# A change to a kernel

A Trainium2 kernel in Tile for eight cores. Each change is traced through the code before it is run; then its result is given, and at the end why.

## The inputs

From the reference program:

~~~python
kernel_name = 'mk_adj_preln_d1_adj_r2_c908dc'
_drawn_inputs = setup_float32
def setup_float32(seed: int=0):
    np.random.seed(seed)
    _w = jnp.asarray
    def _rec_inputs():
        import jax
        import jax.numpy as jnp
        _gk = jax.random.key(0)
        x = -8.776e-05 + 1 * jax.random.normal(jax.random.fold_in(_gk, 1), (10000, 128), jnp.float32)
        _a = jax.random.bernoulli(jax.random.fold_in(_gk, 2), 0.0002, (10000, 10000))
        _a = jnp.logical_or(_a, jnp.eye(10000, dtype=bool))
        _af = _a.astype(jnp.float32)
        _af = _af * jax.random.uniform(jax.random.fold_in(_gk, 3), (10000, 10000), jnp.float32, 0.05, 1)
        adj = _af
        return (x, adj)
    x, adj = _rec_inputs()
    def _L0_gnn_setup():
        import jax, jax.numpy as jnp
        import numpy as np
        N_USER = 10000
        N_ITEM = 10000
        HID = 128
        key = jax.random.key(0)
        k1, k2, k3, k4, k5, k6, k7 = jax.random.split(key, 7)
        scale = 1.0 / np.sqrt(HID)
        return {'user_feat': jax.random.normal(k1, (N_USER, HID), dtype=jnp.float32), 'item_feat': jax.random.normal(k2, (N_ITEM, HID), dtype=jnp.float32), 'adj': jax.random.uniform(k3, (N_USER, N_ITEM), dtype=jnp.float32), 'W_item': jax.random.uniform(k4, (HID, HID), dtype=jnp.float32, minval=-scale, maxval=scale), 'b_item': jax.random.uniform(k5, (HID,), dtype=jnp.float32, minval=-scale, maxval=scale), 'W_user': jax.random.uniform(k6, (HID, HID), dtype=jnp.float32, minval=-scale, maxval=scale), 'b_user': jax.random.uniform(k7, (HID,), dtype=jnp.float32, minval=-scale, maxval=scale)}
    _L0_gnn_all = _L0_gnn_setup()
    _L0_gnn_in = {k: v for k, v in _L0_gnn_all.items() if k in ('item_feat', 'W_item', 'b_item', 'W_user', 'b_user')}
    del _L0_gnn_all
    return {'x': x, 'adj': adj, 'L0_gnn_item_feat': _L0_gnn_in['item_feat'], 'L0_gnn_W_item': _L0_gnn_in['W_item'], 'L0_gnn_b_item': _L0_gnn_in['b_item'], 'L0_gnn_W_user': _L0_gnn_in['W_user'], 'L0_gnn_b_user': _L0_gnn_in['b_user']}
def setup_float32(seed=0):
    import zlib
    import numpy as np
    out = dict(_drawn_inputs(seed))
    spreads = {}
    factors = {}
    for name, (base, spread) in spreads.items():
        noise = np.random.default_rng([zlib.crc32(name.encode()), seed]).standard_normal(out[name].shape)
        drawn = base * np.exp(spread * noise) if base else spread * noise
        out[name] = jnp.asarray(drawn.astype(out[name].dtype))
    for name, factor in factors.items():
        out[name] = (out[name] * factor).astype(out[name].dtype)
    return out
def setup_inputs():
    return {k: jnp.asarray(v).astype(jnp.bfloat16) for k, v in setup_float32(0).items()}
~~~

## The kernel

This version passes the check below.

~~~python
from concourse import bass, mybir, masks
from concourse.libnrt import CoreAddress, get_dma_mask_from_physical
from concourse.replica_groups import logical_to_physical_core_id
BF = mybir.dt.bfloat16
F32 = mybir.dt.float32
U32 = mybir.dt.uint32
AF = mybir.ActivationFunctionType
OP = mybir.AluOpType
E = mybir.EngineType
GROUP = [list(range(8))]
P = 128
R = 1250
NT = 10
NNAT = 8
LAST_SPLIT = [(20, 30), (30, 36), (36, 40)]
def input_shard_spec():
    rows = (("core_a", "core_b", "hbm"), None)
    return {"adj": rows, "x": rows, "L0_gnn_item_feat": (("core_b", "hbm"), None)}
def peer(arm, rank):
    phys = logical_to_physical_core_id(arm.logical - arm.logical % 8 + rank, arm.node_id_4)
    to = CoreAddress.from_physical(phys)
    same = phys == arm.pa.phys
    return to, (0xFFFF if same else get_dma_mask_from_physical(arm.pa.phys, phys))
def kernel(tc, ins, outs):
    nc = tc.nc
    adj, x, out = ins["adj"], ins["x"], outs[0]
    feat = ins["L0_gnn_item_feat"]
    pid = nc.scalar.partition_id()
    with (
        tc.sbuf_pool(name="const", bufs=1) as cp,
        tc.sbuf_pool(name="tr", bufs=6) as trp,
        tc.psum_pool(name="ps", bufs=2) as psp,
        tc.psum_pool(name="pso", bufs=4) as pso,
        tc.manual_schedule(engines={E.SP, E.DVE, E.Activation, E.PE}),
    ):
        fl = cp.tile([P, 10, 2 * P], BF, name="fl")
        wi = cp.tile([P, P], BF, name="wi")
        wu = cp.tile([P, P], BF, name="wu")
        bias = cp.tile([P, 2, P], BF, name="bias")
        ident = cp.tile([P, P], BF, name="ident")
        ones = cp.tile([P, P], BF, name="ones")
        eps = cp.tile([P, 1], F32, name="eps")
        xs = cp.tile([P, NT, P], BF, name="xs")
        nat = [cp.tile([P, 4, 1280], BF, name=f"nat{i}") for i in range(NNAT)]
        nc.sync.dma_start(out=wi[:], in_=ins["L0_gnn_W_item"][:, :])
        nc.sync.dma_start(out=fl[:, 0:9, :], in_=feat[0:2304, :].rearrange("(q p e) f -> p q (e f)", p=P, e=2))
        masks.make_identity(nc, ident[:])
        nc.vector.memset(fl[96:128, 9, :], 0.0)
        nc.vector.memset(bias[:], 0.0)
        nc.vector.memset(ones[:], 0.0)
        nc.vector.memset(ones[0:1, :], 1.0)
        nc.vector.memset(eps[:], 1e-5)
        nc.vector.memset(xs[:, 8:10, :], 0.0)
        nc.sync.dma_start(out=fl[0:98, 9, :], in_=feat[2304:2500, :].rearrange("(p e) f -> p (e f)", e=2))
        nc.scalar.dma_start(out=bias[0:1, 0, :], in_=ins["L0_gnn_b_item"][:].rearrange("(o f) -> o f", o=1))
        nc.scalar.dma_start(out=bias[0:1, 1, :], in_=ins["L0_gnn_b_user"][:].rearrange("(o f) -> o f", o=1))
        nc.scalar.dma_start(out=wu[:], in_=ins["L0_gnn_W_user"][:, :])
        nc.scalar.dma_start(out=xs[:, 0:8, :].rearrange("p (s e) f -> p s (e f)", e=2),
                            in_=x[0:1024, :].rearrange("(s p e) f -> p s (e f)", p=P, e=2))
        nc.scalar.dma_start(out=xs[0:113, 8:10, :].rearrange("p e f -> p (e f)"),
                            in_=x[1024:1250, :].rearrange("(p e) f -> p (e f)", e=2))
        for i in range(1, NNAT, 2):
            nc.gpsimd.memset(nat[i][:, :, 1220:1280], 0.0)
        wT = cp.tile([P, 2, P], BF, name="wT")
        pw = psp.tile([P, 4, P], BF, name="ptr")
        nc.tensor.transpose(pw[:, 0, :], wi[:], ident[:])
        nc.scalar.copy(wT[:, 0, :], pw[:, 0, :])
        hl = cp.tile([P, 20, P], BF, name="hl")
        fT = cp.tile([P, 20, P], BF, name="fT")
        flv = fl[:].rearrange("p q (e f) -> p (q e) f", e=2)
        for g in range(5):
            pt = psp.tile([P, 4, P], BF, name="ptr")
            for k in range(4):
                nc.tensor.transpose(pt[:, k, :], flv[:, 4 * g + k, :], ident[:])
            nc.vector.tensor_copy(fT[:, 4 * g:4 * g + 4, :], pt[:])
        for g in range(5):
            ph = psp.tile([P, 4, P], F32, name="ph")
            for k in range(4):
                u = 4 * g + k
                nc.tensor.matmul(ph[:, k, :], lhsT=ones[:], rhs=bias[:, 0, :], start=True, stop=False)
                nc.tensor.matmul(ph[:, k, :], lhsT=fT[:, u, :], rhs=wT[:, 0, :], start=False, stop=True)
            nc.scalar.copy(hl[:, 4 * g:4 * g + 4, :], ph[:])
        hs = cp.tile([P, 4, 20 * P], BF, name="hs")
        every = cp.tile([P, 7, 5, 2 * P], BF, name="every")
        osb = cp.tile([P, NT, P], BF, name="osb")
        uT = cp.tile([P, NT, P], BF, name="uT")
        un = cp.tile([P, NT, P], BF, name="un")
        st = cp.tile([P, NT, 6], F32, name="st")
        mv = cp.tile([P, NT, 2], F32, name="mv")
        rstd = cp.tile([P, NT], F32, name="rstd")
        def user_branch():
            for t in range(NT):
                nc.vector.bn_stats(st[:, t, :], xs[:, t, :])
            for t in range(NT):
                nc.vector.bn_aggr(mv[:, t, :], st[:, t, :])
            nc.scalar.activation(rstd[:], mv[:, :, 1], AF.Sqrt, bias=eps[:], scale=1.0)
            nc.vector.reciprocal(rstd[:], rstd[:])
            for t in range(NT):
                nc.vector.tensor_scalar(un[:, t, :], xs[:, t, :], mv[:, t, 0:1], rstd[:, t:t + 1],
                                        OP.subtract, OP.mult)
        def user_transposes():
            pw = psp.tile([P, 4, P], BF, name="ptr")
            nc.tensor.transpose(pw[:, 0, :], wu[:], ident[:])
            nc.scalar.copy(wT[:, 1, :], pw[:, 0, :])
            for t0 in range(0, NT, 4):
                n = min(4, NT - t0)
                pt = psp.tile([P, 4, P], BF, name="ptr")
                for k in range(n):
                    nc.tensor.transpose(pt[:, k, :], un[:, t0 + k, :], ident[:])
                nc.scalar.activation(uT[:, t0:t0 + n, :], pt[:, 0:n, :], AF.Relu)
        def hblk(q, e):
            o = (2 * (q // 4) + e) * P
            return hs[:, q % 4, o:o + P]
        pos = {}
        def load(t, hf):
            s, eo = t // 2, t % 2
            rows = adj[256 * s:256 * s + 256, :] if s < 4 else adj[1024:1250, :]
            rows = rows.rearrange("(m e) j -> e m j", e=2)[eo]
            n = nat[(2 * t + hf) % NNAT]
            tr = trp.tile([P, 20, 4, 64], BF, name="tr")
            parts = LAST_SPLIT if (t == NT - 1 and hf == 1) else [(20 * hf, 20 * hf + 20)]
            for qa, qb in parts:
                la = 64 * (qa - 20 * hf)
                w = min(64 * qb, 2500) - 64 * qa
                for a in range(4):
                    c0 = 2500 * a + 64 * qa
                    nb = 4 if s < 4 else 3
                    nc.sync.dma_start(
                        out=n[32 * a:32 * a + 32, 0:nb, la:la + w],
                        in_=rows[0:32 * nb, c0:c0 + w].rearrange("(b r) j -> r b j", r=32))
                    if s == 4:
                        nc.sync.dma_start(out=n[32 * a:32 * a + 17, 3, la:la + w], in_=rows[96:113, c0:c0 + w])
                ql = qa - 20 * hf
                nq = qb - qa
                nc.vector.transpose(
                    tr[:, ql:ql + nq].bitcast(U32).rearrange("p q b r -> p b q r"),
                    n[:, :, la:la + 64 * nq].bitcast(U32).rearrange("p b (q r) -> p b q r", r=32))
            return tr
        def mms(t, hf, tr):
            if hf == 0:
                pos[t] = pso.tile([P, P], F32, name="po")
            po = pos[t]
            for ql in range(20):
                q = hf * 20 + ql
                trv = tr[:, ql, :, :].rearrange("p b (r e) -> p (b r) e", e=2)
                for e in range(2):
                    nc.tensor.matmul(po[:], lhsT=trv[:, :, e], rhs=hblk(q, e), start=(q == 0 and e == 0), stop=False)
            if hf == 1:
                nc.tensor.matmul(po[:], lhsT=uT[:, t, :], rhs=wT[:, 1, :], start=False, stop=False)
                nc.tensor.matmul(po[:], lhsT=ones[:], rhs=bias[:, 1, :], start=False, stop=True)
        with tc.collective(replica_groups=GROUP, shared_outs=[hs[:], every[:]], sems=6) as cc:
            for arm in tc.SwitchCoreId([mybir.EngineType.Pool], n=128):
                me = arm.logical % 8
                k = me % 4
                xf = []
                for i in range(4):
                    dsts = []
                    for r in range(me - k, me - k + 4):
                        to, m = peer(arm, r)
                        assert m == 0xFFFF
                        dsts.append(bass.Dst(hs[32 * k:32 * k + 32, i, :], rid=to.rid, pnc=to.pnc,
                                             write_sem=cc.sems[0].sem))
                    src = hl[32 * i:32 * i + 32, :, :].rearrange("p u f -> p (u f)")
                    xf.append(bass.RemoteDMATransfer(dma_engine_mask=0xF << (4 * i), srcs=[src], dsts=dsts))
                cc.remote_dma_fused(xf)
            cc.wait_inc(cc.sems[0], 64, acquire=[hs[:]])
            def epi(t):
                nc.vector.scalar_tensor_tensor(osb[:, t, :], pos.pop(t)[:], 0.0, xs[:, t, :], OP.max, OP.add)
                if t % 2 == 0:
                    return
                s = t // 2
                sem = cc.sems[1 + s]
                for arm in tc.SwitchCoreId([mybir.EngineType.Pool], n=128):
                    me = arm.logical % 8
                    if me == 0:
                        total = sum(bin(peer(arm, r)[1]).count("1") for r in range(1, 8))
                        cc.wait_inc(sem, total, acquire=[every[:, :, s, :]])
                    else:
                        to, m = peer(arm, 0)
                        cc.remote_dma(every[:, me - 1, s, :], osb[:, t - 1:t + 1, :].rearrange("p e f -> p (e f)"),
                                      remote_sem=sem, pid=to.pnc, routing_id=to.rid, dma_engine_mask=m)
                n = P if s < 4 else 113
                nr = 2 * n
                r0 = 256 * s
                nc.scalar.dma_start(
                    out=out[r0:r0 + nr, :].rearrange("(p e) f -> p (e f)", e=2),
                    in_=osb[0:n, t - 1:t + 1, :].rearrange("p e f -> p (e f)"), cond=pid < 1)
                dst = out[R:, :].rearrange("(k i) f -> i k f", k=7)[r0:r0 + nr]
                nc.scalar.dma_start(
                    out=dst.rearrange("(p e) k f -> p k (e f)", e=2),
                    in_=every[0:n, :, s, :], cond=pid < 1)
            due = {}
            for t in range(NT - 1):
                due.setdefault(2 * t + 2 + max(0, 3 - t), []).append(t)
            trs = [load(0, 0), load(0, 1)]
            user_branch()
            user_transposes()
            mms(0, 0, trs[0])
            mms(0, 1, trs[1])
            for i in range(2, 2 * NT):
                tr = load(i // 2, i % 2)
                mms(i // 2, i % 2, tr)
                for t in due.get(i, []):
                    epi(t)
            epi(NT - 1)
~~~

## The check

Each version is built for the chip and then run in the instruction-level simulator with its race detector on. The run must end, and the outputs must be finite and agree with the reference within bounds. A version can fail by a data race, a semaphore race, a deadlock, NaN or inf, wrong values, a read of memory that it has not written, or a refusal by the build. The simulator fills memory that was never written with NaN and refuses most reads of bytes that still belong to an earlier tile. Tile gives a tile its slot at its first write; tiles of one tag take their slots in the order in which the code first writes them, while other ready work may be reordered; a deadlock over slots is found when the kernel is built.

## Change 1, to the kernel above

~~~diff
--- before.py
+++ after.py
@@ -11,7 +11,7 @@
 P = 128
 R = 1250
 NT = 10
-NNAT = 8
+NNAT = 6
 LAST_SPLIT = [(20, 30), (30, 36), (36, 40)]
 def input_shard_spec():
     rows = (("core_a", "core_b", "hbm"), None)
@@ -25,7 +25,6 @@
     nc = tc.nc
     adj, x, out = ins["adj"], ins["x"], outs[0]
     feat = ins["L0_gnn_item_feat"]
-    pid = nc.scalar.partition_id()
     with (
         tc.sbuf_pool(name="const", bufs=1) as cp,
         tc.sbuf_pool(name="tr", bufs=6) as trp,
@@ -36,14 +35,17 @@
         fl = cp.tile([P, 10, 2 * P], BF, name="fl")
         wi = cp.tile([P, P], BF, name="wi")
         wu = cp.tile([P, P], BF, name="wu")
-        bias = cp.tile([P, 2, P], BF, name="bias")
+        bias = cp.tile([P, P], BF, name="bias")
+        bi = cp.tile([P, P], BF, name="bi")
         ident = cp.tile([P, P], BF, name="ident")
         ones = cp.tile([P, P], BF, name="ones")
         eps = cp.tile([P, 1], F32, name="eps")
         xs = cp.tile([P, NT, P], BF, name="xs")
+        natl = [cp.tile([P, 4, 64 * (b - a)], BF, name=f"natl{a}") for a, b in LAST_SPLIT]
         nat = [cp.tile([P, 4, 1280], BF, name=f"nat{i}") for i in range(NNAT)]
-        nc.sync.dma_start(out=wi[:], in_=ins["L0_gnn_W_item"][:, :])
-        nc.sync.dma_start(out=fl[:, 0:9, :], in_=feat[0:2304, :].rearrange("(q p e) f -> p q (e f)", p=P, e=2))
+        nc.scalar.dma_start(out=wi[:], in_=ins["L0_gnn_W_item"][:, :])
+        nc.sync.dma_start(out=fl[:, 0:5, :], in_=feat[0:1280, :].rearrange("(q p e) f -> p q (e f)", p=P, e=2))
+        nc.sync.dma_start(out=fl[:, 5:9, :], in_=feat[1280:2304, :].rearrange("(q p e) f -> p q (e f)", p=P, e=2))
         masks.make_identity(nc, ident[:])
         nc.vector.memset(fl[96:128, 9, :], 0.0)
         nc.vector.memset(bias[:], 0.0)
@@ -52,13 +54,16 @@
         nc.vector.memset(eps[:], 1e-5)
         nc.vector.memset(xs[:, 8:10, :], 0.0)
         nc.sync.dma_start(out=fl[0:98, 9, :], in_=feat[2304:2500, :].rearrange("(p e) f -> p (e f)", e=2))
-        nc.scalar.dma_start(out=bias[0:1, 0, :], in_=ins["L0_gnn_b_item"][:].rearrange("(o f) -> o f", o=1))
-        nc.scalar.dma_start(out=bias[0:1, 1, :], in_=ins["L0_gnn_b_user"][:].rearrange("(o f) -> o f", o=1))
+        nc.scalar.dma_start(out=bi[:], in_=ins["L0_gnn_b_item"][:].rearrange("(o f) -> o f", o=1).broadcast_to([P, P]))
+        nc.scalar.dma_start(out=bias[0:1, :], in_=ins["L0_gnn_b_user"][:].rearrange("(o f) -> o f", o=1))
         nc.scalar.dma_start(out=wu[:], in_=ins["L0_gnn_W_user"][:, :])
         nc.scalar.dma_start(out=xs[:, 0:8, :].rearrange("p (s e) f -> p s (e f)", e=2),
                             in_=x[0:1024, :].rearrange("(s p e) f -> p s (e f)", p=P, e=2))
         nc.scalar.dma_start(out=xs[0:113, 8:10, :].rearrange("p e f -> p (e f)"),
                             in_=x[1024:1250, :].rearrange("(p e) f -> p (e f)", e=2))
+        for n in natl:
+            nc.gpsimd.memset(n[:, 3, :], 0.0)
+        nc.gpsimd.memset(natl[-1][:, :, 2500 - 64 * LAST_SPLIT[-1][0]:], 0.0)
         for i in range(1, NNAT, 2):
             nc.gpsimd.memset(nat[i][:, :, 1220:1280], 0.0)
         wT = cp.tile([P, 2, P], BF, name="wT")
@@ -68,19 +73,25 @@
         hl = cp.tile([P, 20, P], BF, name="hl")
         fT = cp.tile([P, 20, P], BF, name="fT")
         flv = fl[:].rearrange("p q (e f) -> p (q e) f", e=2)
+        hcopies = []
+        pts = {}
+        def f_transposes(g):
+            pts[g] = psp.tile([P, 4, P], BF, name="ptr")
+            for k in range(4):
+                nc.tensor.transpose(pts[g][:, k, :], flv[:, 4 * g + k, :], ident[:])
+            nc.scalar.copy(fT[:, 4 * g:4 * g + 4, :], pts[g][:])
+        f_transposes(0)
         for g in range(5):
-            pt = psp.tile([P, 4, P], BF, name="ptr")
-            for k in range(4):
-                nc.tensor.transpose(pt[:, k, :], flv[:, 4 * g + k, :], ident[:])
-            nc.vector.tensor_copy(fT[:, 4 * g:4 * g + 4, :], pt[:])
-        for g in range(5):
+            if g < 4:
+                f_transposes(g + 1)
             ph = psp.tile([P, 4, P], F32, name="ph")
             for k in range(4):
                 u = 4 * g + k
-                nc.tensor.matmul(ph[:, k, :], lhsT=ones[:], rhs=bias[:, 0, :], start=True, stop=False)
-                nc.tensor.matmul(ph[:, k, :], lhsT=fT[:, u, :], rhs=wT[:, 0, :], start=False, stop=True)
-            nc.scalar.copy(hl[:, 4 * g:4 * g + 4, :], ph[:])
-        hs = cp.tile([P, 4, 20 * P], BF, name="hs")
+                nc.tensor.matmul(ph[:, k, :], lhsT=fT[:, u, :], rhs=wT[:, 0, :], start=True, stop=True)
+            hcopies.append(nc.vector.tensor_tensor(hl[:, 4 * g:4 * g + 4, :], ph[:],
+                                                   bi[:].rearrange("p (o f) -> p o f", o=1).broadcast_to([P, 4, P]),
+                                                   OP.add))
+        hs = [cp.tile([P, 4, 10 * P], BF, name=f"hs{i}") for i in range(2)]
         every = cp.tile([P, 7, 5, 2 * P], BF, name="every")
         osb = cp.tile([P, NT, P], BF, name="osb")
         uT = cp.tile([P, NT, P], BF, name="uT")
@@ -109,32 +120,37 @@
                     nc.tensor.transpose(pt[:, k, :], un[:, t0 + k, :], ident[:])
                 nc.scalar.activation(uT[:, t0:t0 + n, :], pt[:, 0:n, :], AF.Relu)
         def hblk(q, e):
-            o = (2 * (q // 4) + e) * P
-            return hs[:, q % 4, o:o + P]
+            o = (2 * (q % 20 // 4) + e) * P
+            return hs[q // 20][:, q % 4, o:o + P]
         pos = {}
+        gates = {(0, 1, 0): [2], (0, 1, 2): [4]}
         def load(t, hf):
             s, eo = t // 2, t % 2
             rows = adj[256 * s:256 * s + 256, :] if s < 4 else adj[1024:1250, :]
             rows = rows.rearrange("(m e) j -> e m j", e=2)[eo]
             n = nat[(2 * t + hf) % NNAT]
             tr = trp.tile([P, 20, 4, 64], BF, name="tr")
-            parts = LAST_SPLIT if (t == NT - 1 and hf == 1) else [(20 * hf, 20 * hf + 20)]
-            for qa, qb in parts:
-                la = 64 * (qa - 20 * hf)
+            parts = [(20 * hf, 20 * hf + 20, n)]
+            if t == NT - 1 and hf == 1:
+                parts = [(qa, qb, natl[i]) for i, (qa, qb) in enumerate(LAST_SPLIT)]
+            for qa, qb, n in parts:
                 w = min(64 * qb, 2500) - 64 * qa
                 for a in range(4):
                     c0 = 2500 * a + 64 * qa
                     nb = 4 if s < 4 else 3
-                    nc.sync.dma_start(
-                        out=n[32 * a:32 * a + 32, 0:nb, la:la + w],
+                    d = nc.sync.dma_start(
+                        out=n[32 * a:32 * a + 32, 0:nb, 0:w],
                         in_=rows[0:32 * nb, c0:c0 + w].rearrange("(b r) j -> r b j", r=32))
+                    for h in gates.get((t, hf, a), []):
+                        tc.add_manual_dep(d.ins, hcopies[h].ins.name,
+                                          mybir.DependencyInfo(mybir.DependencyClass.Sync, mybir.DependencyReason.DATA))
                     if s == 4:
-                        nc.sync.dma_start(out=n[32 * a:32 * a + 17, 3, la:la + w], in_=rows[96:113, c0:c0 + w])
+                        nc.sync.dma_start(out=n[32 * a:32 * a + 17, 3, 0:w], in_=rows[96:113, c0:c0 + w])
                 ql = qa - 20 * hf
                 nq = qb - qa
                 nc.vector.transpose(
                     tr[:, ql:ql + nq].bitcast(U32).rearrange("p q b r -> p b q r"),
-                    n[:, :, la:la + 64 * nq].bitcast(U32).rearrange("p b (q r) -> p b q r", r=32))
+                    n[:, :, 0:64 * nq].bitcast(U32).rearrange("p b (q r) -> p b q r", r=32))
             return tr
         def mms(t, hf, tr):
             if hf == 0:
@@ -147,48 +163,49 @@
                     nc.tensor.matmul(po[:], lhsT=trv[:, :, e], rhs=hblk(q, e), start=(q == 0 and e == 0), stop=False)
             if hf == 1:
                 nc.tensor.matmul(po[:], lhsT=uT[:, t, :], rhs=wT[:, 1, :], start=False, stop=False)
-                nc.tensor.matmul(po[:], lhsT=ones[:], rhs=bias[:, 1, :], start=False, stop=True)
-        with tc.collective(replica_groups=GROUP, shared_outs=[hs[:], every[:]], sems=6) as cc:
-            for arm in tc.SwitchCoreId([mybir.EngineType.Pool], n=128):
-                me = arm.logical % 8
-                k = me % 4
-                xf = []
-                for i in range(4):
-                    dsts = []
-                    for r in range(me - k, me - k + 4):
-                        to, m = peer(arm, r)
-                        assert m == 0xFFFF
-                        dsts.append(bass.Dst(hs[32 * k:32 * k + 32, i, :], rid=to.rid, pnc=to.pnc,
-                                             write_sem=cc.sems[0].sem))
-                    src = hl[32 * i:32 * i + 32, :, :].rearrange("p u f -> p (u f)")
-                    xf.append(bass.RemoteDMATransfer(dma_engine_mask=0xF << (4 * i), srcs=[src], dsts=dsts))
-                cc.remote_dma_fused(xf)
-            cc.wait_inc(cc.sems[0], 64, acquire=[hs[:]])
+                nc.tensor.matmul(po[:], lhsT=ones[:], rhs=bias[:], start=False, stop=True)
+        with tc.collective(replica_groups=GROUP, shared_outs=[hs[0][:], hs[1][:], every[:]], sems=7) as cc:
+            for hf in range(2):
+                for arm in tc.SwitchCoreId([E.Pool], n=128):
+                    me = arm.logical % 8
+                    k = me % 4
+                    xf = []
+                    for i in range(4):
+                        dsts = []
+                        for r in range(me - k, me - k + 4):
+                            to, m = peer(arm, r)
+                            assert m == 0xFFFF
+                            dsts.append(bass.Dst(hs[hf][32 * k:32 * k + 32, i, :], rid=to.rid, pnc=to.pnc,
+                                                 write_sem=cc.sems[hf].sem))
+                        src = hl[32 * i:32 * i + 32, 10 * hf:10 * hf + 10, :].rearrange("p u f -> p (u f)")
+                        xf.append(bass.RemoteDMATransfer(dma_engine_mask=0xF << (4 * i), srcs=[src], dsts=dsts))
+                    cc.remote_dma_fused(xf)
+            for hf in range(2):
+                cc.wait_inc(cc.sems[hf], 64, acquire=[hs[hf][:]])
             def epi(t):
                 nc.vector.scalar_tensor_tensor(osb[:, t, :], pos.pop(t)[:], 0.0, xs[:, t, :], OP.max, OP.add)
                 if t % 2 == 0:
                     return
                 s = t // 2
-                sem = cc.sems[1 + s]
+                sem = cc.sems[2 + s]
                 for arm in tc.SwitchCoreId([mybir.EngineType.Pool], n=128):
                     me = arm.logical % 8
                     if me == 0:
                         total = sum(bin(peer(arm, r)[1]).count("1") for r in range(1, 8))
+                        n = P if s < 4 else 113
+                        r0 = 256 * s
+                        nc.gpsimd.dma_start(
+                            out=out[r0:r0 + 2 * n, :].rearrange("(p e) f -> p (e f)", e=2),
+                            in_=osb[0:n, t - 1:t + 1, :].rearrange("p e f -> p (e f)"))
                         cc.wait_inc(sem, total, acquire=[every[:, :, s, :]])
+                        dst = out[R:, :].rearrange("(k i) f -> i k f", k=7)[r0:r0 + 2 * n]
+                        nc.gpsimd.dma_start(
+                            out=dst.rearrange("(p e) k f -> p k (e f)", e=2),
+                            in_=every[0:n, :, s, :])
                     else:
                         to, m = peer(arm, 0)
                         cc.remote_dma(every[:, me - 1, s, :], osb[:, t - 1:t + 1, :].rearrange("p e f -> p (e f)"),
                                       remote_sem=sem, pid=to.pnc, routing_id=to.rid, dma_engine_mask=m)
-                n = P if s < 4 else 113
-                nr = 2 * n
-                r0 = 256 * s
-                nc.scalar.dma_start(
-                    out=out[r0:r0 + nr, :].rearrange("(p e) f -> p (e f)", e=2),
-                    in_=osb[0:n, t - 1:t + 1, :].rearrange("p e f -> p (e f)"), cond=pid < 1)
-                dst = out[R:, :].rearrange("(k i) f -> i k f", k=7)[r0:r0 + nr]
-                nc.scalar.dma_start(
-                    out=dst.rearrange("(p e) k f -> p k (e f)", e=2),
-                    in_=every[0:n, :, s, :], cond=pid < 1)
             due = {}
             for t in range(NT - 1):
                 due.setdefault(2 * t + 2 + max(0, 3 - t), []).append(t)
~~~

### Trace

1. The hunks, in order.
- `NNAT` goes from 8 to 6, and `pid` is removed.
- `bias` becomes `[P, P]`, with a new `bi` `[P, P]`; three `natl` tiles of 640, 384 and 256 columns are added.
- `wi` loads through `nc.scalar`; the `fl` load splits at 1280 rows.
- `bi` is filled by a broadcast DMA; Pool memsets are added on `natl`.
- `f_transposes(g)` is interleaved with the `ph` groups. `fT` copies move to ScalarE, the bias matmul goes, and a VectorE add writes `hl`.
- `hs` becomes two `[P, 4, 1280]` tiles, with a new `hblk`.
- `gates` adds manual dependencies to two DMAs of `load(0, 1)`.
- The last half tile uses `natl`, and `la` is dropped.
- There are two fused sends with two waits, `sems=7`, and `cc.sems[2 + s]`.
- Output DMAs move to `nc.gpsimd` inside the `me == 0` arm.

2. Rotation of `nat`. The slot is `(2 * t + hf) % 6`. Load 0 takes slot 0, load 5 slot 5, load 6 (t=3, hf=0) slot 0, load 17 slot 5, load 18 slot 0. Since 6 is even, hf=1 always lands in an odd slot. Does the pad exist there? For hf=1, `w = min(2560, 2500) - 1280 = 1220`, and `nc.gpsimd.memset(nat[i][:, :, 1220:1280], 0.0)` runs for i = 1, 3, 5. An even slot receives all 1280 columns. No odd slot is ever written beyond 1220, so the pad stays zero.

3. Short rows in t=8 and t=9. With s=4, blocks 0 to 2 are full and block 3 has 17 rows per 32 partitions. Loads 16, 17 and 18 use slots 4, 5 and 0, all filled earlier by loads 10, 11 and 12 (s=2, s=2 and s=3, with `nb = 4`). The 15 remaining rows hold finite old adjacency values under the same tile name. They reach only output rows beyond 113, which `osb[0:n` with n=113 leaves out. That is no unwritten read.

4. `natl` at load 19. Parts are (20,30), (30,36), (36,40), with w = 640, 384 and 2500-2304 = 196. Blocks 0:3 are written for all four `a`, so all 128 partitions. Block 3 is zeroed by `nc.gpsimd.memset(n[:, 3, :], 0.0)` and then receives 17 rows per quadrant. For the last tile, `2500 - 64 * LAST_SPLIT[-1][0]` is 196, so columns 196:256 are zeroed in every block. The transpose reads `0:64 * nq` = 640, 384, 256: exactly the widths. In `tr`, `ql` is 0, 10, 16 and ends at 20. All bytes have writers. The DMAs overlap the memset of block 3, but both are tile accesses and Tile orders that write-after-write pair.

5. Is dropping `la` safe elsewhere? For an ordinary part, `la = 64 * (20*hf - 20*hf) = 0`. Closed by that arithmetic.

6. Prologue loads. `fl[:, 0:5]` takes 5·256 = 1280 rows and `fl[:, 5:9]` takes 1024, up to 2304. Row 256q+2p+e keeps its place. `bi` has one writer, a DMA with a repeated source; the Trainium skill's DMA page allows a source to repeat. `bias[0:1, :]` follows the full memset of `bias`, and `ones` is nonzero only in row 0, so the user bias matmul still gives the bias once per row.

7. PSUM and slots in the feature phase. Tag `ptr` has two slots: `pw`, pts[0], pts[1], up to pts[4]. pts[1] needs the slot of `pw`, released after `nc.scalar.copy(wT[:, 0, :]`, which precedes the copy of pts[0] on ScalarE. PE order is T0, T1, M0, T2, M1, T3, M2, T4, M3, M4. T2 waits for the copy of pts[0], which depends only on T0. `ph` at g=2 waits for the VectorE add of g=0, which needs M0 and `bi`. No arrow points back. The banks remain 2 + 2 + 4 = 8.

8. Does each `start=True` in one `ph` bank destroy an earlier k? The PSUM page says only bits are cleared and data stays. Each k is now a single complete matmul, so nothing later accumulates onto cleared bits. Columns 0-127 through 384-511 survive.

9. The add: `hl[:, 4g:4g+4] = ph + bi`. One tensor input is in PSUM and one in SBUF; the Vector limit is one PSUM tensor input. The output is bf16 in SBUF, and `bi` is broadcast with a zero step on a free dimension. Five trips cover u = 0 to 19. The bias formerly came through PE and is now added in fp32 before the cast, giving the same sum up to rounding.

10. The gates. `load(0, 1)` at a=0 is made to depend on `hcopies[2]`, at a=2 on `hcopies[4]`. Could SP, VectorE and the data form a cycle? The adds are issued on VectorE before any `load` transpose. They need `fl`, whose three SP DMAs precede every adjacency DMA, and `bi` and `wi` from ScalarE's queue. The ScalarE DMA into `xs[0:113, 8:10, :]` waits for an early VectorE memset. So the adds complete without the gated DMA. If the edge had the opposite direction, adds 2 and 4 would wait for a DMA whose preceding SP work does not need those adds. That is no cycle either. The call has no `reason=`; whether that argument has a default is not printed.

11. `hblk`. Formerly u = 2·(q//4)+e. Now q=0 gives half 0, local 0; q=19 gives half 0, local 8+e; q=20 gives half 1, local 0+e, which is global 10+e as before; q=39 gives half 1, local 8+e, global 18+e. The index q%4 is unchanged because 20 is a multiple of 4. The sends take `hl[..., 10 * hf:10 * hf + 10, :]`, 1280 columns, equal to the row of `hs[hf]`. Values match.

12. Semaphores of the exchange. Each core receives from four senders, four transfers each, four mask bits per transfer: 4·4·4 = 64 per half. `write_sem=cc.sems[hf].sem` keeps the halves apart, so `wait_inc(cc.sems[hf], 64` cannot be met by the other half. Epilogue semaphores are indices 2 to 6, and `sems=7` covers them.

13. Could a wait stand before its own send on Pool, which is outside `manual_schedule`? In code order both sends precede both waits. Even wait 0 ahead of send 1 would be satisfied, as every send 0 is out. Wait 1 ahead of send 1 would hang all cores, but the text orders send then wait within the same collective object; the builder's ordering of these calls is not printed, and the printed order is safe.

14. Does half 0 of the send read unfinished `hl`? It reads u 0-9, from adds g=0, 1, 2; Tile sees those writes and reads. Half 1 reads u 10-19, from g=2, 3, 4. `mms(0, 0` reads `hs[0]` and `mms(0, 1` reads `hs[1]`, each named in an `acquire`.

15. Output in the arm. Core 0's Pool issues the DMA from `osb`, then `cc.wait_inc(sem, total, acquire=[every[:, :, s, :]])`, then the DMA from `every`. The `osb` slices are written once by VectorE, with a tracked dependency. The remote writes are complete at the wait, since the DMA from `every` stands after it on the same issuing engine. Rows r0..r0+2n are 0-255 up to 1024-1249, and the second DMA addresses `R + k·1250 + i`: disjoint from the first. With `cond=pid < 1` gone, the arm restricts both writes to core 0, and no remaining line uses `pid`. Descriptors: 128·7 = 896 runs of 512 B, far fewer than an element-wise pattern would give.

16. Can core 0's Pool stall anyone? It blocks only at a remote arrival; cores 1-7 send after their own `osb` and never wait on core 0 at that stage. VectorE, PE and SP need nothing from Pool after the `hs` waits. The count `total` is built as before from the same masks.

17. Space. `nat` falls by 20480 B per partition, `natl` adds 10240 B, `bi` replaces the second half of `bias`, and `hs` totals the same 20480 B. The total shrinks.

18. Weighing. No step found a fault. The riskiest new access is the read of `every` by Pool's DMA inside the arm, closed by the `cc.wait_inc` directly above it; next is the half exchange, closed by separate semaphores counting 64 each. The remaining doubt is the builder's acceptance of `add_manual_dep` without a reason and of DMAs in a Pool arm. The forecast is a pass.

Verdict before the run: it passes the check (chance of passing: 80 in 100).

### Result

The version passed the check.

## Why change 1 passed

A near version read memory that it had not written, or went out of bounds:

~~~text
concourse.bass_interp.WorkerFailure: Worker process crashed during simulation: 1 (exit code 1), 2 (exit code 1), 3 (exit code 1), 4 (exit code 1), 5 (exit code 1), 6 (exit code 1), 7 (exit code 1), 8 (exit code 1)
Worker 1 raised RuntimeError: Attempt to read data for sbuf tensor natl20_117 (id: 15) accessed memory that's partially uninitialized
(The other workers' errors are in this exception's `raised`, and on stderr.)
~~~

From that version to this one:

~~~diff
--- before.py
+++ after.py
@@ -62,5 +62,7 @@
         nc.scalar.dma_start(out=xs[0:113, 8:10, :].rearrange("p e f -> p (e f)"),
                             in_=x[1024:1250, :].rearrange("(p e) f -> p (e f)", e=2))
-        nc.vector.memset(natl[-1][:, :, 2500 - 64 * LAST_SPLIT[-1][0]:], 0.0)
+        for n in natl:
+            nc.gpsimd.memset(n[:, 3, :], 0.0)
+        nc.gpsimd.memset(natl[-1][:, :, 2500 - 64 * LAST_SPLIT[-1][0]:], 0.0)
         for i in range(1, NNAT, 2):
             nc.gpsimd.memset(nat[i][:, :, 1220:1280], 0.0)
~~~

The easiest place to break is the last half tile. In the kernel before the change, load 19 reused `nat[3]` (19 mod 8), which loads 3 and 11 had filled with `nb = 4`. The bytes it left alone were therefore stale but written.

The change gives that load its own `natl` tiles, each used once. With s = 4, the DMAs write columns `0:w` of blocks 0 to 2 in all 128 partitions, and block 3 only in `n[32 * a:32 * a + 17, 3, 0:w]`. That leaves 15 of every 32 partitions, 60 in all, while `nc.vector.transpose` reads `n[:, :, 0:64 * nq]` across all 128. `nc.gpsimd.memset(n[:, 3, :], 0.0)`, run over every tile in `natl`, writes those bytes first. The separate memset of columns 196 to 255 covers the pad of the last tile.

The near version lacked the block 3 loop. Its message names `natl20_117`, the first of the three tiles, as "partially uninitialized"; the only printed line that reads these tiles is `nc.vector.transpose`. Its pad memset covered only `natl[-1]`, so moving that line to Pool is not what cured the failure. The rule, that a read of unwritten bytes is refused, comes from the check and the message. The zeros that stay in those 60 partitions of block 3 reach only rows from 113 up, which `osb[0:n` and `every[0:n` drop at n = 113.

On a chip. No chip run of this version is shown, and a pass in the simulator leaves that open.

The trace in hindsight. Step 4 decided it: it paired the 17 rows with the block 3 memset, though step 18 ranked another access as riskiest.

Step 13 is false in "Wait 1 ahead of send 1 would hang all cores": `cc.wait_inc` by default only declares a count and executes nothing. Step 15 is false in "The remote writes are complete at the wait, since the DMA from `every` stands after it on the same issuing engine": the call holds no engine, and `acquire=[every[:, :, s, :]]` makes that later read wait for the count. Step 16 is false in "It blocks only at a remote arrival": the first Pool DMA also waits for `osb` from VectorE. None changes the outcome.

The pass settles step 18's doubts: the build accepts `add_manual_dep` without a reason, and DMAs in a Pool arm.

To carry over. When a reused buffer is replaced by a fresh tile for a partial load, list every byte the consumer reads that the load leaves out, because earlier loads no longer fill it, and check that a memset covers each such byte in every new tile.
